# Two attention layers, one causal, each with a mixture-of-experts layer

A Trainium2 kernel in raw Bass, and a series of changes to it. Each change is traced through the code, then its result is given.

Each attention layer runs 32 sequences through a software pipeline in which the tensor, scalar and vector engines walk the same loop from `-AHEAD` to `B + 2`, gpsimd walks it to `B - 1`, and each handles several sequences at different stages in one iteration. The tensor engine computes scores three sequences ahead for the row maxima, turns the maxima, recomputes the scores transposed with the maximum subtracted, mixes the values, and turns and projects the output. The vector engine reduces, normalises and adds to `x_res`, the scalar engine takes exponentials and copies PSUM out, and gpsimd splits the maxima into two bf16 parts and masks. PSUM is divided by bank: `s_pair` takes two, `st_bank` three, and `o_bank`, `ot_bank` and `m_bank` one each. Counting semaphores order every hand-over, with wait values mostly derived from the sequence number.

## The inputs

The reference program's inputs, by name, type and shape:

~~~text
x: float32 [32, 128, 128]
ctx_1024: float32 [32, 128, 128]
L0_xattn_w_q: float32 [128, 128]
L0_xattn_b_q: float32 [128]
L0_xattn_w_k: float32 [128, 128]
L0_xattn_b_k: float32 [128]
L0_xattn_w_v: float32 [128, 128]
L0_xattn_b_v: float32 [128]
L0_xattn_w_o: float32 [128, 128]
L0_xattn_b_o: float32 [128]
L0_ffn_gate_w: float32 [8, 128]
L0_ffn_expert_w: float32 [8, 128, 128]
L1_xattn_Wq: float32 [128, 128]
L1_xattn_bq: float32 [128]
L1_xattn_Wk: float32 [128, 128]
L1_xattn_bk: float32 [128]
L1_xattn_Wv: float32 [128, 128]
L1_xattn_bv: float32 [128]
L1_xattn_Wo: float32 [128, 128]
L1_xattn_bo: float32 [128]
L1_ffn_router_w: float32 [128, 8]
L1_ffn_gate_proj: float32 [8, 128, 352]
L1_ffn_up_proj: float32 [8, 128, 352]
L1_ffn_down_proj: float32 [8, 352, 128]
~~~

## The kernel

This version passes the check below. Parts that the changes do not touch are left out, as marked.

~~~python
from contextlib import ExitStack
import concourse.bass as bass
from concourse import mybir
ALU = mybir.AluOpType
ACT = mybir.ActivationFunctionType
AX_X = mybir.AxisListType.X
F32 = mybir.dt.float32
BF16 = mybir.dt.bfloat16
FP16 = mybir.dt.float16
I32 = mybir.dt.int32
B = 32
T = 128
D = 128
H = 16
DH = D // H
G = 4
NG = B // G
GT = G * T
VW = DH + 1
H2 = H // 2
RUNS = ((0, 0, 3), (3, 0, 2), (5, 0, 1))
K_RUNS = ((0, 0, 3), (3, 1, 2), (5, 2, 1))
PROD = 6 * DH
HALF = 64
AHEAD = 3
QK_BUFS = 3
QK_IN = 16 * 4
STORED = 16 * len(RUNS)
C4 = 4
NC = H // C4
E = 8
F = 352
FCH = ((0, 128), (128, 128), (256, 96))
SLOTS = 2 * B + E
ROW = D + 2
LIST = B * T + T
PADS = 2 * E
SPARE = 2 * B * T
NEG = -1e30
EPS = 1e-5
def earlier(count):
    return max(count, 0) if isinstance(count, int) else count
class Group:
    def __init__(self, turn, p):
        self.turn, self.p, self.n = turn, p, turn * 2 + p
    def after(self):
        return Group(self.turn, 1) if self.p == 0 else Group(self.turn + 1, 0)
    def before(self):
        return Group(self.turn, 0) if self.p == 1 else Group(self.turn - 1, 1)
class Seq:
    def __init__(self, g, b):
        self.g, self.b, self.m, self.p, self.turn = g, b, g.n * G + b, b % 2, g.n * (G // 2) + b // 2
# ... lines 53 to 59 left out
def middle_groups(eng, body, count=NG):
    for n in range(1, count - 1):
        body(Group(n // 2, n % 2))
def seq(n):
    return 0 <= n < B
FIRST, LAST = Group(0, 0), Group(NG // 2 - 1, 1)
NQ = SLOTS // G
LAST_TILES = Group(NQ // 2 - 1, 1)
def build(nc, a, out):
    ctx = ExitStack()
    in_use = []
    def sem(name):
        in_use.append(nc.alloc_semaphore(name=name))
        return in_use[-1]
# ... lines 74 to 77 left out
    def scratch(name, shape, dt):
        return nc.dram_tensor(name, shape, dt, kind="Internal").ap()
    with ctx:
        def sb(name, shape, dt=F32, to=ctx):
            return to.enter_context(nc.sbuf_tensor(name, shape, dt))
        banks = ctx.enter_context(nc.psum_tensor("bank", [128, 8 * 512], F32))
# ... lines 84 to 88 left out
        ident = sb("ident", [128, 128])
        ident4 = sb("ident4", [128, 4, 128], BF16)
        future = sb("future", [128, 128], BF16)
        earlier_tokens = sb("earlier_tokens", [128, 128], BF16)
        all_tokens = sb("all_tokens", [128, 128], BF16)
# ... lines 94 to 105 left out
        minus_half, epsilon = sb("minus_half", [128, G]), sb("epsilon", [128, G])
        pool_cell, dve_cell = sb("pool_cell", [128, NC]), sb("dve_cell", [128, 1])
        rank = sb("expert_rank", [128, G, E])
        padding = sb("padding", [128, PADS, ROW])
# ... lines 110 to 114 left out
        early_in = [nc.alloc_semaphore(name=f"early_in{l}") for l in range(2)]
# ... lines 116 to 124 left out
        def prepare():
# ... lines 126 to 128 left out
            with ExitStack() as own, nc.Block() as block:
# ... lines 130 to 145 left out
                def _(sp):
                    for to, src in loads:
                        sp.dma_start(to, src, allow_slow_non_contiguous=True).then_inc(loaded, 16)
                    sp.wait_ge(loaded, 16 * len(loads))
                @block.gpsimd
                def _(pool):
                    pool.memset(ident[:], 0.0).then_inc(zeroed, 1)
                    pool.memset(ident4[:], 0.0).then_inc(zeroed, 1)
                    pool.memset(future[:], 0.0).then_inc(zeroed, 1)
                    pool.memset(pick[:], 0.0).then_inc(zeroed, 1)
                    pool.memset(earlier_tokens[:], 1.0).then_inc(zeroed, 1)
# ... lines 157 to 167 left out
                    pool.affine_select(out=ident[:], in_=ident[:], compare_op=ALU.not_equal, fill=1.0, base=0,
                                       pattern=[[-1, 128]], channel_multiplier=1).then_inc(made, 1)
                    pool.affine_select(out=ident4[:], in_=ident4[:], compare_op=ALU.not_equal, fill=1.0, base=0,
                                       pattern=[[0, 4], [-1, 128]], channel_multiplier=1).then_inc(made, 1)
                    pool.affine_select(out=future[:], in_=future[:], compare_op=ALU.is_ge, fill=NEG, base=0,
                                       pattern=[[1, 128]], channel_multiplier=-1).then_inc(made, 1)
                    pool.affine_select(out=earlier_tokens[:], in_=earlier_tokens[:], compare_op=ALU.is_gt, fill=0.0,
# ... lines 175 to 184 left out
                def _(pe):
                    pe.wait_ge(loaded, 16 * len(loads))
                    pe.wait_ge(made, 4)
                    for i in range(4):
                        pe.transpose(bank[0][:, i * D:(i + 1) * D], w_raw[i][:], ident[:])
                    for e in range(E):
                        pe.transpose(bank[1 + e // 4][:, e % 4 * D:(e % 4 + 1) * D], e_raw[:, e, :], ident[:])
                    pe.transpose(bank[3][:, 0:E], g_raw[:], ident[0:E, 0:E]).then_inc(turned, 1)
                @block.vector
                def _(dve):
                    dve.wait_ge(counted, 1)
                    dve.tensor_copy(tile_no[:], tile_no_i[:])
                    dve.wait_ge(loaded, 16 * len(loads))
                    for i, w in enumerate((wq, wk)):
                        dve.tensor_copy(w[1][:].rearrange("p (d h) -> p d h", d=DH),
                                        qk_raw[i][:].rearrange("p (h d) -> p d h", d=DH))
                    dve.wait_ge(turned, 1)
                    for i, w in enumerate((wq, wk)):
                        dve.tensor_copy(w[0][:].rearrange("p (d h) -> p d h", d=DH),
                                        bank[0][:, i * D:(i + 1) * D].rearrange("p (h d) -> p d h", d=DH))
                    for i, w in enumerate((wv, wo)):
                        dve.tensor_copy(w[0][:], bank[0][:, (i + 2) * D:(i + 3) * D])
                    for c in range(2):
                        dve.tensor_copy(expert0_w[:, 4 * c:4 * c + 4, :], bank[1 + c][:].rearrange("p (e d) -> p e d", e=4))
                    dve.tensor_copy(gate0_w[:], bank[3][:, 0:E]).then_inc(kept, 1)
# ... lines 210 to 236 left out
        def rows(x, g):
            return x[bass.ds(g.n * G, G)].rearrange("b t d -> t b d")
        def project():
            KEYS = 2
# ... lines 241 to 246 left out
            with ExitStack() as own, nc.Block() as block:
# ... lines 248 to 259 left out
                def _(sp):
# ... lines 261 to 278 left out
                    for n in range(NG):
                        if n + 3 < NG:
                            load(Group((n + 3) // 2, (n + 3) % 2))
                        store(Group(n // 2, n % 2))
                        if n >= 2 and n - 2 < QK_BUFS:
                            early(n - 2)
                    sp.wait_ge(filled, 16)
# ... lines 286 to 323 left out
                def _(act):
                    def keep(g):
                        act.wait_ge(c_turned, g.n + 1)
                        act.wait_ge(v_ps, earlier((g.n - 1) * 2))
                        act.copy(c_t[g.p][:], ct_bank[:]).then_inc(c_kept, 1)
                        act.wait_ge(x_turned, g.n + 1)
                        act.wait_ge(kq_ps, earlier((g.n - 1) * 3))
                        act.copy(x_t[g.p][:], xt_bank[:]).then_inc(x_kept, 1)
                    def first_parts(g):
                        for i, (_, b, _) in enumerate(items):
                            act.wait_ge(kq_ps, g.n * 3 + i + 1)
                            act.wait_ge(kq_out[g.p][i], earlier(g.turn * STORED))
                            act.activation(part(g, i, 0), kq_bank[i][:], ACT.Identity, bias=b[:]).then_inc(part0, 1)
                    def second_parts(g):
                        for i in range(3):
                            act.wait_ge(rest0, g.n * 3 + i + 1)
                            act.copy(part(g, i, 1), rest[i][:]).then_inc(part1, 1)
                    def body(g, last=False):
                        if not last:
                            keep(g.after())
                        first_parts(g)
                        second_parts(g)
                    keep(FIRST)
                    body(FIRST)
                    middle_groups(act, body)
                    body(LAST, last=True)
# ... lines 350 to 384 left out
                def _(pool):
                    def cut(g, i):
                        pool.wait_ge(part1, g.n * 3 + i + 1)
                        pool.wait_ge(kq_out[g.p][i], earlier(g.turn * STORED))
                        pool.tensor_tensor(part(g, i, 2), rest[i][:], part(g, i, 1), ALU.subtract
                                           ).then_inc(part2, 1)
                    row_rstd(pool, FIRST, ln)
                    row_rstd(pool, FIRST.after(), ln)
                    for n in range(NG):
                        g = Group(n // 2, n % 2)
                        if n + 2 < NG:
                            row_rstd(pool, g.after().after(), ln)
                        for i in range(3):
                            cut(g, i)
        def attention(l):
            causal = l == 1
            scale = DH ** -0.5
            s = lambda name: sem(f"a{l}_{name}")
            qk_in = [s(f"qk_in{p}") for p in range(QK_BUFS)]
            s_ps, max_s, hi_s, split_s, mt_ps, mt_s = s("s_ps"), s("max"), s("hi"), s("split"), s("mt_ps"), s("mt")
            st_ps, exp_s, masked_s, pv_s = s("st_ps"), s("exp"), s("masked"), s("pv")
            ot_s, ot_ps, rec_s, norm_s, on_ps, on_s = s("ot"), s("ot_ps"), s("rec"), s("norm"), s("on_ps"), s("on")
            y_ps, y_s, biased_s, zero_s = s("y_ps"), s("y"), s("biased"), s("zero")
            cleared = s("cleared")
            ready_s = masked_s if causal else exp_s
            PAIRS = NC // 2
            with ExitStack() as own, nc.Block() as block:
                neg_max = [sb(f"nm{l}{p}", [128, H], to=own) for p in range(2)]
                max_parts = [sb(f"mp{l}{p}", [128, 2, HALF], BF16, own) for p in range(2)]
                max_t = [sb(f"mt{l}{p}", [128, T], BF16, own) for p in range(3)]
                probs = [sb(f"pr{l}{c}", [128, C4 * T], to=own) for c in range(NC)]
                o_t = [sb(f"ot{l}{p}", [128, C4 * T], to=own) for p in range(2)]
                rec = [sb(f"rc{l}{p}", [128, H], to=own) for p in range(2)]
                o_n = [sb(f"on{l}{p}", [128, D], to=own) for p in range(2)]
                o_nt = [sb(f"ont{l}{p}", [128, T], to=own) for p in range(2)]
                s_pair, st_bank, o_bank, ot_bank, m_bank = banks[:, 0:1024], bank[2:5], bank[5], bank[6], bank[7]
                max_bank = m_bank[:, 0:T // 2].bitcast(BF16)
                def columns(n):
                    return (n // G) % QK_BUFS, slice(n % G * T, (n % G + 1) * T)
                def half(a, rows):
                    return slice(a * HALF, a * HALF + rows)
                @block.sync
                def _(sp):
                    def load(g):
                        sp.wait_ge(st_ps, (g - QK_BUFS + 1) * G * PAIRS)
                        for side in "kq":
                            load_side(sp, l, g, side, qk_in[g % QK_BUFS])
                    for g in range(QK_BUFS, NG):
                        load(g)
                    for g in range(NG - QK_BUFS, NG):
                        sp.wait_ge(qk_in[g % QK_BUFS], g // QK_BUFS * QK_IN)
                @block.tensor
                def _(pe):
                    def scores(n, u):
                        buf, t = columns(n)
                        if u == 0 and n % G == 0:
                            if n // G < QK_BUFS:
                                pe.wait_ge(early_in[l], QK_BUFS * QK_IN)
                            else:
                                pe.wait_ge(qk_in[buf], n // G // QK_BUFS * QK_IN)
                        pe.wait_ge(max_s, earlier(n * PAIRS + u))
                        if causal:
                            for a in range(2):
                                pe.matmul(s_pair[:, a * 512:(a + 1) * 512], future[:],
                                          ident4[:].rearrange("p a b -> p (a b)"), start=True, stop=False,
                                          skip_group_check=True)
                        for j in range(C4):
                            for a in range(2):
                                mm = pe.matmul(s_pair[:, (a * C4 + j) * T:(a * C4 + j + 1) * T],
                                               qq[buf][half(a, PROD), u * C4 + j, t], kk[buf][half(a, PROD), u * C4 + j, t],
                                               start=not causal, stop=True, skip_group_check=causal)
                        mm.then_inc(s_ps, 1)
                    def turn_maxima(n):
                        pe.wait_ge(split_s, n + 1)
                        pe.wait_ge(mt_s, n)
                        pe.wait_ge(y_s, earlier(n - 3))
                        pe.transpose(max_bank, max_parts[n % 2][:].rearrange("q a r -> q (a r)"), ident4[:, 0, :]).then_inc(mt_ps, 1)
                    def scores_t(n, u):
                        buf, t = columns(n)
                        if u == 0:
                            pe.wait_ge(mt_s, n + 1)
                        k = n * NC + u * 2
                        pe.wait_ge(exp_s, earlier(k - 1))
                        to = [st_bank[(k + a) % 3] for a in range(2)]
                        for j in range(C4):
                            for a in range(2):
                                pe.matmul(to[a][:, j * T:(j + 1) * T], kk[buf][half(a, PROD), u * C4 + j, t],
                                          qq[buf][half(a, PROD), u * C4 + j, t], start=True, stop=False, skip_group_check=True)
                            for a in range(2):
                                mm = pe.matmul(to[a][:, j * T:(j + 1) * T], pick[half(a, HALF), u * C4 + j, :],
                                               max_t[n % 3][half(a, HALF), :], start=False, stop=True, skip_group_check=True)
                        mm.then_inc(st_ps, 1)
                    def mix(n, c):
                        if c == 0:
                            pe.wait_ge(ot_s, n)
                        pe.wait_ge(ready_s, n * NC + c + 1)
                        for j in range(C4):
                            mm = pe.matmul(o_bank[32 * j:32 * j + VW, c * T:(c + 1) * T],
                                           values[l][:, n, c % 2 * H2 + c // 2 * C4 + j, :], probs[c][:, j * T:(j + 1) * T],
                                           start=True, stop=True)
                        mm.then_inc(pv_s, 1)
                    def turn_output(n):
                        pe.wait_ge(ot_s, n + 1)
                        pe.wait_ge(norm_s, n)
                        for c in range(NC):
                            to = c % 2 * PAIRS + c // 2
                            mm = pe.transpose(ot_bank[:, to * T:(to + 1) * T], o_t[n % 2][:, c * T:(c + 1) * T], ident[:])
                        mm.then_inc(ot_ps, 1)
                    def turn_normalised(n):
                        pe.wait_ge(norm_s, n + 1)
                        pe.wait_ge(mt_s, min(n + 4, B))
                        pe.wait_ge(y_s, n)
                        pe.transpose(m_bank[:, 0:T], o_n[n % 2][:], ident[:]).then_inc(on_ps, 1)
                    def project_out(n):
                        pe.wait_ge(on_s, n + 1)
                        pe.matmul(m_bank[:, 0:D], o_nt[n % 2][:], wo[l][:], start=True, stop=True).then_inc(y_ps, 1)
                    pe.wait_ge(zero_s, 1)
                    for n in range(-AHEAD, B + 3):
                        if seq(n + AHEAD):
                            scores(n + AHEAD, 0)
                        if seq(n):
                            scores_t(n, 0)
                        if seq(n + 1):
                            turn_maxima(n + 1)
                        if seq(n - 1):
                            mix(n - 1, 2)
                            mix(n - 1, 3)
                        if seq(n + AHEAD):
                            scores(n + AHEAD, 1)
                        if seq(n):
                            scores_t(n, 1)
                        if seq(n - 2):
                            turn_normalised(n - 2)
                        if seq(n - 1):
                            turn_output(n - 1)
                        if seq(n - 2):
                            project_out(n - 2)
                        if seq(n):
                            mix(n, 0)
                            mix(n, 1)
                @block.scalar
                def _(act):
                    def exponential(n, c):
                        act.wait_ge(st_ps, n * PAIRS + c // 2 + 1)
                        act.wait_ge(pv_s, earlier((n - 1) * NC + c + 1))
                        act.activation(probs[c][:], st_bank[(n * NC + c) % 3][:], ACT.Exp, scale=scale).then_inc(exp_s, 1)
                    def keep_output(n):
                        act.wait_ge(pv_s, (n + 1) * NC)
                        act.wait_ge(ot_ps, earlier(n - 1))
                        act.copy(o_t[n % 2][:], o_bank[:]).then_inc(ot_s, 1)
                    def keep_normalised(n):
                        act.wait_ge(on_ps, n + 1)
                        act.wait_ge(y_ps, earlier(n - 1))
                        act.copy(o_nt[n % 2][:], m_bank[:, 0:T]).then_inc(on_s, 1)
                    def keep_maxima(n):
                        act.wait_ge(mt_ps, n + 1)
                        act.wait_ge(st_ps, earlier((n - 2) * PAIRS))
                        act.copy(max_t[n % 3][:], max_bank).then_inc(mt_s, 1)
                    for n in range(-AHEAD, B + 3):
                        if seq(n):
                            exponential(n, 0)
                        if seq(n + 1):
                            keep_maxima(n + 1)
                        if seq(n):
                            exponential(n, 1)
                        if seq(n - 1):
                            keep_output(n - 1)
                        if seq(n - 2):
                            keep_normalised(n - 2)
                        if seq(n):
                            exponential(n, 2)
                            exponential(n, 3)
                @block.vector
                def _(dve):
                    def reduce_pair(n, u):
                        dve.wait_ge(s_ps, n * PAIRS + u + 1)
                        if u == 0:
                            dve.wait_ge(split_s, earlier(n - 1))
                        dve.tensor_reduce(neg_max[n % 2][:, u * 2 * C4:(u + 1) * 2 * C4],
                                          s_pair.rearrange("q (h k) -> q h k", k=T), AX_X, ALU.max,
                                          negate=True).then_inc(max_s, 1)
                    def normalise(n):
                        view = ot_bank.rearrange("q (h w) -> q h w", w=32)
                        dve.wait_ge(ot_ps, n + 1)
                        dve.reciprocal(rec[n % 2][:].unsqueeze(2), view[:, :, DH:VW]).then_inc(rec_s, 1)
                        dve.wait_ge(rec_s, n + 1)
                        dve.wait_ge(on_ps, earlier(n - 1))
                        dve.tensor_tensor(o_n[n % 2][:].rearrange("q (h d) -> q h d", d=DH), view[:, :, 0:DH],
                                          rec[n % 2][:].unsqueeze(2).broadcast_to([128, H, DH]), ALU.mult
                                          ).then_inc(norm_s, 1)
                    def add(n):
                        dve.wait_ge(y_ps, n + 1)
                        dve.wait_ge(biased_s, n // G + 1)
                        dve.tensor_tensor(x_res[:, n, :], m_bank[:, 0:D], x_res[:, n, :], ALU.add).then_inc(y_s, 1)
                    dve.memset(o_bank[:], 0.0).then_inc(zero_s, 1)
                    for n in range(-AHEAD, B + 3):
                        if seq(n - 3):
                            add(n - 3)
                        if seq(n + AHEAD):
                            reduce_pair(n + AHEAD, 0)
                        if seq(n - 2):
                            normalise(n - 2)
                        if seq(n + AHEAD):
                            reduce_pair(n + AHEAD, 1)
                @block.gpsimd
                def _(pool):
                    def bias(g):
                        x = x_res[:, g * G:(g + 1) * G, :]
                        pool.tensor_tensor(x, x, bo[l][:].unsqueeze(1).broadcast_to([128, G, D]), ALU.add).then_inc(biased_s, 1)
                    def mask(n, c):
                        pool.wait_ge(exp_s, n * NC + c + 1)
                        pool.affine_select(out=probs[c][:], in_=probs[c][:], compare_op=ALU.is_ge, fill=0.0, base=0,
                                           pattern=[[0, C4], [1, T]], channel_multiplier=-1).then_inc(masked_s, 1)
                    def split(n):
                        by_half = neg_max[n % 2][:].rearrange("q (u a j) -> q a u j", u=2, a=2)
                        high, low = (max_parts[n % 2][:, :, k * H2:(k + 1) * H2].rearrange("q a (u j) -> q a u j", u=2)
                                     for k in range(2))
                        pool.wait_ge(max_s, (n + 1) * PAIRS)
                        pool.wait_ge(mt_ps, earlier(n - 1))
                        pool.tensor_copy(high, by_half).then_inc(hi_s, 1)
                        pool.wait_ge(hi_s, n + 1)
                        pool.tensor_tensor(low, by_half, high, ALU.subtract).then_inc(split_s, 1)
                    for p in range(2):
                        pool.memset(max_parts[p][:], 0.0).then_inc(cleared, 1)
                    pool.wait_ge(cleared, 2)
                    for n in range(-AHEAD, B):
                        if causal and seq(n):
                            mask(n, 0)
                        if seq(n + 2):
                            split(n + 2)
                        if causal and seq(n):
                            for c in range(1, NC):
                                mask(n, c)
                        if seq(n) and n % G == 1:
                            bias(n // G)
        def experts0():
            s = lambda name: sem(f"e0_{name}")
            q_out = [s(f"q_out{p}") for p in range(2)]
            sum_s, turned, kept, sc_ps = s("sum"), s("turned"), s("kept"), s("sc_ps")
            top_s, tie_s, rank_s, best_s, hot_s = s("top"), s("tie"), s("rank"), s("best"), s("hot")
            hot_ps, chosen_s, y_ps, y_s, z_ps, z_s = s("hot_ps"), s("chosen"), s("y_ps"), s("y"), s("z_ps"), s("z")
            q_turned, q_kept, q_ps = s("q_turned"), s("q_kept"), s("q_ps")
            part0, rest0, part1, part2 = s("part0"), s("rest0"), s("part1"), s("part2")
            with ExitStack() as own, nc.Block() as block:
                two = lambda name, shape, dt=F32: [sb(f"e0{name}{p}", shape, dt, own) for p in range(2)]
                ln, q_ln = Norm("e0_ln", own), Norm("e0_qln", own)
                xn_t, q_t = (two(k, [128, G * D]) for k in ("xt", "qt"))
# ... lines 632 to 643 left out
                def _(sp):
                    def store_queries(g):
                        sp.wait_ge(part2, g.n + 1)
                        store_parts(sp, q_parts[g.n], parts[g.p], RUNS, q_out[g.p])
                    def early(g):
                        sp.wait_ge(q_out[g % 2], STORED * (g // 2 + 1))
                        load_side(sp, 1, g, "q", early_in[1])
                    for g in range(QK_BUFS):
                        load_side(sp, 1, g, "k", early_in[1])
                    for n in range(NG):
                        store_queries(Group(n // 2, n % 2))
                        if n >= 2 and n - 2 < QK_BUFS:
                            early(n - 2)
                    for p in range(2):
                        sp.wait_ge(q_out[p], STORED * (NG // 2))
                @block.gpsimd
                def _(pool):
                    def add_rows(g):
                        pool.wait_ge(ln.xn_s, g.n + 1)
                        pool.wait_ge(q_ln.xn_s, earlier(g.n - 1))
                        pool.tensor_tensor(x_flat(g), x_flat(g), ln.xn[g.p][:].rearrange("t g d -> t (g d)"), ALU.add
                                           ).then_inc(sum_s, 1)
                    def cut(g):
                        pool.wait_ge(part1, g.n + 1)
                        pool.tensor_tensor(parts[g.p][:, 2, :], rest[:], parts[g.p][:, 1, :], ALU.subtract).then_inc(part2, 1)
                    row_rstd(pool, FIRST, ln)
                    add_rows(FIRST)
                    row_rstd(pool, FIRST.after(), ln)
                    add_rows(FIRST.after())
                    def body(g, last=False):
                        if not last:
                            row_rstd(pool, g.after(), ln)
                        row_rstd(pool, g.before(), q_ln)
                        if not last:
                            add_rows(g.after())
                        cut(g.before())
                    middle_groups(pool, body)
                    body(LAST, last=True)
                    row_rstd(pool, LAST, q_ln)
                    cut(LAST)
                @block.vector
                def _(dve):
# ... lines 686 to 710 left out
                    def add(g):
                        dve.wait_ge(z_ps, g.n + 1)
                        dve.wait_ge(sum_s, g.n + 1)
                        dve.tensor_tensor(x_flat(g), z_bank[:], x_flat(g), ALU.add).then_inc(z_s, 1)
# ... lines 715 to 720 left out
                    def query_rest(g):
                        dve.wait_ge(part0, g.n + 1)
                        dve.wait_ge(part2, earlier(g.n))
                        dve.scalar_tensor_tensor(out=rest[:], in0=q_bank[:], scalar=bq[1][:], in1=parts[g.p][:, 0, :],
                                                 op0=ALU.add, op1=ALU.subtract).then_inc(rest0, 1)
                    def body(g, first=False, last=False):
                        choose(g, 0)
                        if not last:
                            stats(g.after())
                        choose(g, 1)
                        if not first:
                            add(g.before())
                        choose(g, 2)
                        if not first:
                            query_stats(g.before())
                        choose(g, 3)
                        if not last:
                            apply(g.after())
                        choose(g, 4)
                        if not first:
                            query_apply(g.before())
                        choose(g, 5)
                        choose(g, 6)
                        if not last:
                            route(g.after())
                        choose(g, 7)
                        if not first:
                            query_rest(g.before())
                    stats(FIRST)
# ... lines 750 to 759 left out
                def _(pe):
# ... lines 761 to 773 left out
                    def spread(g, e):
# ... lines 775 to 777 left out
                        for t in range(G):
                            mm = pe.matmul(hot_bank[e % 2][:, t * T:(t + 1) * T],
                                           hot[g.p][:, t, e:e + 1].broadcast_to([128, 128]), ident4[:, 0, :],
                                           start=True, stop=True)
                        mm.then_inc(hot_ps, 1)
                    def expert(g, e):
                        pe.wait_ge(chosen_s, g.n * E + e + 1)
                        if e == 0:
                            pe.wait_ge(y_s, earlier(g.n))
                        pe.matmul(y_bank[:], expert0_w[:, e, :], chosen[e % 2][:], start=(e == 0), stop=(e == E - 1)
                                  ).then_inc(y_ps, 1)
                    def turn_back(g):
                        pe.wait_ge(y_s, g.n + 1)
                        pe.wait_ge(z_s, earlier(g.n))
                        for t in range(G):
# ... lines 793 to 800 left out
                    def queries(g):
                        pe.wait_ge(q_kept, g.n + 1)
                        pe.wait_ge(rest0, earlier(g.n))
                        pe.matmul(q_bank[:], wq[1][:], q_t[g.p][:], start=True, stop=True).then_inc(q_ps, 1)
                    def body(g, first=False, last=False):
                        if first:
                            spread(g, 0)
# ... lines 808 to 810 left out
                        for e in range(E):
                            expert(g, e)
                            if e + 2 < E:
                                spread(g, e + 2)
                            if e == 3 and not last:
                                turn(g.after())
                            if e == 5 and not last:
                                score(g.after())
                            if e == 5 and not first:
                                turn_queries(g.before())
                            if e == 6 and not first:
                                queries(g.before())
                        if not last:
                            spread(g.after(), 0)
                            spread(g.after(), 1)
# ... lines 826 to 834 left out
                def _(act):
# ... lines 836 to 840 left out
                    def keep_sum(g):
                        act.wait_ge(y_ps, (g.n + 1) * E)
                        act.wait_ge(z_ps, earlier(g.n))
                        act.copy(y_t[:], y_bank[:]).then_inc(y_s, 1)
                    def query_parts(g):
                        act.wait_ge(q_ps, g.n + 1)
# ... lines 847 to 851 left out
                    def keep_queries(g):
                        act.wait_ge(q_turned, g.n + 1)
                        act.wait_ge(q_ps, earlier(g.n))
                        act.copy(q_t[g.p][:], qt_bank[:]).then_inc(q_kept, 1)
                    def body(g, first=False, last=False):
                        if not last:
                            keep_turned(g.after())
                        if not first:
                            keep_queries(g.before())
                            query_parts(g.before())
                        keep_sum(g)
                        if not first:
                            query_second(g.before())
                    keep_turned(FIRST)
# ... lines 866 to 882 left out
        def route_rows(router_w, gate_w, up_w, down_w, w_in, tile_expert, tile_row):
# ... lines 884 to 888 left out
            STEPS = 29
            SENT = 16 * 2 * G
            with ExitStack() as mine, nc.Block() as block:
# ... lines 892 to 895 left out
                GE = [128, G, E]
# ... lines 897 to 914 left out
                def _(pool):
                    def move(g):
# ... lines 917 to 921 left out
                        for i in range(2 * G):
                            pool.indirect_dma_start(
                                sorted_in[:], bass.IndirectOffsetOnAxis(ap=place_i[g.p][:, i:i + 1], axis=0),
                                row[g.p][:, i, :], None).then_inc(moved[g.p], 16)
                    def body(g, last=False):
                        if not last:
                            row_rstd(pool, g.after().after(), ln)
                        move(g)
# ... lines 930 to 980 left out
                def _(act):
# ... lines 982 to 985 left out
                    def lay_rows(g):
# ... lines 987 to 990 left out
                        act.copy(of_choice[:, :, 1, 0:D], ln.xn[g.p][:]).then_inc(copied_s, 1)
                    def exponential(g):
                        act.wait_ge(small, g.n * STEPS + 2)
                        act.activation(probs[:], shifted[:], ACT.Exp).then_inc(exp_s, 1)
                    def body(g):
                        exponential(g)
                        keep_turned(g.after())
                        lay_rows(g.after())
# ... lines 999 to 1007 left out
                    middle_groups(act, body)
                    exponential(LAST)
                    act.wait_ge(w_in["experts"], 16 * (2 + len(FCH)))
                @block.vector
                def _(dve):
# ... lines 1013 to 1025 left out
                    def route(g):
                        done[0] = g.n * STEPS
                        scores = sc_bank[g.p][:, 0:G * E].rearrange("t (g e) -> t g e", e=E)
                        dve.wait_ge(sc_ps, g.n + 1)
                        step(dve.tensor_reduce(top[:], scores, AX_X, ALU.max))
                        step(dve.tensor_tensor(shifted[:], scores, wide(top), ALU.subtract))
                        dve.wait_ge(exp_s, g.n + 1)
                        step(dve.tensor_reduce(total[:], probs[:], AX_X, ALU.add))
# ... lines 1034 to 1064 left out
                        dve.tensor_copy(place_i[g.p][:], place[:]).then_inc(placed_s, 1)
                    def body(g, last=False):
                        if not last:
                            stats(g.after().after())
                        route(g)
                        if not last:
                            apply(g.after().after())
                    dve.wait_ge(numbered, 2)
# ... lines 1073 to 1118 left out
        def run_experts(gate_w, up_w, down_w, tile_expert, tile_row):
# ... lines 1120 to 1124 left out
            with ExitStack() as mine, nc.Block() as block:
# ... lines 1126 to 1136 left out
                def _(sp):
                    def load(g):
                        sp.wait_ge(turned, earlier(g.n - 1))
                        sp.wait_ge(tags_s, earlier(g.n - 1))
                        for t in range(G):
                            at = sp.value_load(tile_row[0:1, bass.ds(g.n * G + t, 1)], min_val=0, max_val=E * LIST + E * T - T)
                            sp.dma_start(x_g[g.p][:, t, :], sorted_in[bass.ds(at, T)]).then_inc(x_in[g.p], 16)
                    all_groups(sp, load, NQ)
                @block.gpsimd
                def _(pool):
                    def send(q):
                        pool.wait_ge(begun, earlier(q.m - 1))
                        pool.wait_ge(y_s, q.m + 1)
                        pool.tensor_tensor(pool_cell[:, q.p:q.p + 1], epsilon[:, 0:1], epsilon[:, 0:1], ALU.mult
                                           ).then_inc(begun, 1)
                        pool.indirect_dma_start(
                            results[:], bass.IndirectOffsetOnAxis(ap=result[q.g.p][:, q.b:q.b + 1], axis=0),
                            y_g[q.p][:], None).then_inc(y_out[q.p], 16)
                    def body(g):
                        for t in range(G):
                            send(Seq(g, t))
                    all_groups(pool, body, NQ)
                    for p in range(2):
                        pool.wait_ge(y_out[p], 16 * (SLOTS // 2))
                @block.tensor
                def _(pe):
# ... lines 1163 to 1184 left out
                    def down(q, e):
                        pe.wait_ge(hidden_s, 2 * (q.m + 1))
                        pe.wait_ge(y_s, earlier(q.m - 1))
                        for f, (f0, fn) in enumerate(FCH):
                            mm = pe.matmul(y_bank[q.p][:, 0:D], acts_t[q.p][0:fn, f * T:(f + 1) * T],
                                           down_w[0:fn, bass.ds(e, 1), f, :].rearrange("f e d -> f (e d)"),
                                           start=(f == 0), stop=(f == len(FCH) - 1))
                        mm.then_inc(down_ps, 1)
                    def body(g, first=False, last=False):
                        experts = {}
                        for t in range(G):
# ... lines 1196 to 1212 left out
                def _(act):
# ... lines 1214 to 1227 left out
                    def keep_out(q):
# ... lines 1229 to 1232 left out
                        act.activation(y_g[q.p][:], y_bank[q.p][:, 0:D], ACT.Copy, scale=share[q.g.p][:, q.b:q.b + 1]
                                       ).then_inc(y_s, 1)
                    def body(g, first=False, last=False):
                        for t in range(G):
                            q = Seq(g, t)
# ... lines 1238 to 1252 left out
                def _(dve):
                    def activate(q):
                        dve.wait_ge(silu_s, q.m + 1)
                        dve.wait_ge(up_ps, q.m + 1)
                        dve.wait_ge(hidden_ps, earlier(q.m - 1))
                        dve.tensor_tensor(acts[q.p][:], up_bank[q.p][:, 0:F], silu[q.p][:], ALU.mult).then_inc(act_s, 1)
                    def keep_tags(g):
                        dve.wait_ge(x_in[g.p], (g.turn + 1) * 16 * G)
                        for p in range(2):
                            dve.wait_ge(y_out[p], earlier((g.n - 1) * 16 * (G // 2)))
                        dve.tensor_copy(share[g.p][:].unsqueeze(2), x_g[g.p][:, :, D:D + 1])
                        dve.tensor_copy(result[g.p][:].unsqueeze(2), x_g[g.p][:, :, D + 1:ROW].bitcast(I32)).then_inc(tags_s, 1)
                    def body(g, last=False):
                        for t in range(G):
                            activate(Seq(g, t))
                            if t == G - 1 and not last:
                                keep_tags(g.after())
                    keep_tags(FIRST)
                    body(FIRST)
                    middle_groups(dve, body, NQ)
                    body(LAST_TILES, last=True)
# ... lines 1274 to 1282 left out
                def _(sp):
                    def load(g):
                        sp.wait_ge(sum_s, earlier(g.n - 1))
                        sp.dma_start(y_g[g.p][:], rows(by_token, g)).then_inc(x_in[g.p], 16)
                    all_groups(sp, load)
                @block.scalar
                def _(act):
                    def store(g):
                        act.wait_ge(sum_s, g.n + 1)
                        act.dma_start(rows(x_dst, g), x_sum[g.p][:]).then_inc(x_out[g.p], 16)
                    all_groups(act, store)
                    for p in range(2):
                        act.wait_ge(x_out[p], 16 * (NG // 2))
                @block.vector
                def _(dve):
                    def add(g):
                        dve.wait_ge(x_in[g.p], (g.turn + 1) * 16)
                        dve.wait_ge(x_out[g.p], earlier(g.turn * 16))
                        dve.tensor_tensor(x_sum[g.p][:], x_res[:, g.n * G:(g.n + 1) * G, :], y_g[g.p][:, :, 0:D], ALU.add).then_inc(first_s, 1)
                        dve.wait_ge(first_s, g.n + 1)
                        dve.tensor_tensor(x_sum[g.p][:], x_sum[g.p][:], y_g[g.p][:, :, D:2 * D], ALU.add).then_inc(sum_s, 1)
                    all_groups(dve, add)
# ... lines 1305 to 1315 left out
INS = ["x", "ctx_1024",
# ... lines 1317 to 1320 left out
def kernel(**inputs):
# ... lines 1322 to 1326 left out
    for name in INS:
        arrays[name] = np.ascontiguousarray(inputs[name])
        aps[name] = nc.dram_tensor(name, arrays[name].shape, mybir.dt.from_np(arrays[name].dtype), kind="ExternalInput").ap()
    out = nc.dram_tensor("out", (B, T, D), F32, kind="ExternalOutput").ap()
# ... lines 1331 to 1334 left out
~~~

## The check

Each version is built for the chip and then run in the instruction-level simulator with its race detector on. The run must end, and the outputs must be finite and agree with the reference within bounds. A version can fail by a data race (a PSUM bank conflict among them), a semaphore race, a deadlock, NaN or inf, wrong values, a read of memory that it has not written, or a refusal by the build. The simulator fills memory that was never written with NaN and refuses most reads of bytes that still belong to an earlier tile.

## Change 1, to the kernel above

~~~diff
--- before.py
+++ after.py
@@ -457,7 +457,7 @@
                     def turn_maxima(n):
                         pe.wait_ge(split_s, n + 1)
                         pe.wait_ge(mt_s, n)
-                        pe.wait_ge(y_s, earlier(n - 3))
+                        pe.wait_ge(y_s, earlier(n - 4))
                         pe.transpose(max_bank, max_parts[n % 2][:].rearrange("q a r -> q (a r)"), ident4[:, 0, :]).then_inc(mt_ps, 1)
                     def scores_t(n, u):
                         buf, t = columns(n)
@@ -492,7 +492,7 @@
                         mm.then_inc(ot_ps, 1)
                     def turn_normalised(n):
                         pe.wait_ge(norm_s, n + 1)
-                        pe.wait_ge(mt_s, min(n + 4, B))
+                        pe.wait_ge(mt_s, min(n + 5, B))
                         pe.wait_ge(y_s, n)
                         pe.transpose(m_bank[:, 0:T], o_n[n % 2][:], ident[:]).then_inc(on_ps, 1)
                     def project_out(n):
@@ -504,8 +504,8 @@
                             scores(n + AHEAD, 0)
                         if seq(n):
                             scores_t(n, 0)
-                        if seq(n + 1):
-                            turn_maxima(n + 1)
+                        if seq(n + 2):
+                            turn_maxima(n + 2)
                         if seq(n - 1):
                             mix(n - 1, 2)
                             mix(n - 1, 3)
@@ -543,8 +543,8 @@
                     for n in range(-AHEAD, B + 3):
                         if seq(n):
                             exponential(n, 0)
-                        if seq(n + 1):
-                            keep_maxima(n + 1)
+                        if seq(n + 2):
+                            keep_maxima(n + 2)
                         if seq(n):
                             exponential(n, 1)
                         if seq(n - 1):
~~~

The change issues turn_maxima and keep_maxima one sequence further ahead, for n + 2 instead of n + 1, and shifts the y_s wait in turn_maxima and the mt_s wait in turn_normalised by one to match. Two things are to be checked: whether each use of m_bank is read before the next one writes it, and whether keep_maxima overwrites a max_t buffer only after its last scores_t read.

In iteration n the tensor queue writes `m_bank` in `turn_maxima(n + 2)`, `turn_normalised(n - 2)` and `project_out(n - 2)`. Before them stands `project_out(n - 3)`, read by `add(n - 3)`. Called with n + 2, `pe.wait_ge(y_s, earlier(n - 4))` asks for n - 2, the count that `add(n - 3)` leaves. `turn_normalised(n - 2)` asks `mt_s` for `min(n + 3, B)`, which `keep_maxima(n + 2)` supplies after copying `max_bank`. `project_out(n - 2)` waits for `on_s` n - 1, so `keep_normalised` has read. Nothing here needs later tensor work: `keep_maxima(n + 2)` follows only `exponential(n, 0)` in its scalar iteration, and `split(n + 2)` needs scores from the previous iteration and, when causal, `mask(n, 0)`. Both rest on `scores_t(n, 0)`, issued before `turn_maxima(n + 2)`.

`max_t` has three buffers, so `keep_maxima(n + 2)` replaces the maxima of sequence n - 1. Its wait `act.wait_ge(st_ps, earlier((n - 2) * PAIRS))` asks for 2n. At two increments a sequence, the 2n-th belongs to `scores_t(n - 1, 1)`, the last reader of that buffer. The overwrite follows the read.

Verdict: it passes the check.

Result: the version passed the check.

## Change 2, on top of change 1

~~~diff
--- before.py
+++ after.py
@@ -418,7 +418,7 @@
                 o_n = [sb(f"on{l}{p}", [128, D], to=own) for p in range(2)]
                 o_nt = [sb(f"ont{l}{p}", [128, T], to=own) for p in range(2)]
                 s_pair, st_bank, o_bank, ot_bank, m_bank = banks[:, 0:1024], bank[2:5], bank[5], bank[6], bank[7]
-                max_bank = m_bank[:, 0:T // 2].bitcast(BF16)
+                max_bank = ot_bank[:, 0:T // 2].bitcast(BF16)
                 def columns(n):
                     return (n // G) % QK_BUFS, slice(n % G * T, (n % G + 1) * T)
                 def half(a, rows):
@@ -443,21 +443,21 @@
                             else:
                                 pe.wait_ge(qk_in[buf], n // G // QK_BUFS * QK_IN)
                         pe.wait_ge(max_s, earlier(n * PAIRS + u))
-                        if causal:
-                            for a in range(2):
-                                pe.matmul(s_pair[:, a * 512:(a + 1) * 512], future[:],
-                                          ident4[:].rearrange("p a b -> p (a b)"), start=True, stop=False,
-                                          skip_group_check=True)
                         for j in range(C4):
                             for a in range(2):
                                 mm = pe.matmul(s_pair[:, (a * C4 + j) * T:(a * C4 + j + 1) * T],
                                                qq[buf][half(a, PROD), u * C4 + j, t], kk[buf][half(a, PROD), u * C4 + j, t],
-                                               start=not causal, stop=True, skip_group_check=causal)
+                                               start=True, stop=not causal, skip_group_check=causal)
+                        if causal:
+                            for a in range(2):
+                                mm = pe.matmul(s_pair[:, a * 512:(a + 1) * 512], future[:],
+                                               ident4[:].rearrange("p a b -> p (a b)"), start=False, stop=True,
+                                               skip_group_check=True)
                         mm.then_inc(s_ps, 1)
                     def turn_maxima(n):
                         pe.wait_ge(split_s, n + 1)
                         pe.wait_ge(mt_s, n)
-                        pe.wait_ge(y_s, earlier(n - 4))
+                        pe.wait_ge(norm_s, earlier(n - 3))
                         pe.transpose(max_bank, max_parts[n % 2][:].rearrange("q a r -> q (a r)"), ident4[:, 0, :]).then_inc(mt_ps, 1)
                     def scores_t(n, u):
                         buf, t = columns(n)
@@ -492,27 +492,27 @@
                         mm.then_inc(ot_ps, 1)
                     def turn_normalised(n):
                         pe.wait_ge(norm_s, n + 1)
-                        pe.wait_ge(mt_s, min(n + 5, B))
                         pe.wait_ge(y_s, n)
                         pe.transpose(m_bank[:, 0:T], o_n[n % 2][:], ident[:]).then_inc(on_ps, 1)
                     def project_out(n):
                         pe.wait_ge(on_s, n + 1)
                         pe.matmul(m_bank[:, 0:D], o_nt[n % 2][:], wo[l][:], start=True, stop=True).then_inc(y_ps, 1)
+                    def both_scores(n, u):
+                        if causal and seq(n):
+                            scores_t(n, u)
+                        if seq(n + AHEAD):
+                            scores(n + AHEAD, u)
+                        if not causal and seq(n):
+                            scores_t(n, u)
                     pe.wait_ge(zero_s, 1)
                     for n in range(-AHEAD, B + 3):
-                        if seq(n + AHEAD):
-                            scores(n + AHEAD, 0)
-                        if seq(n):
-                            scores_t(n, 0)
+                        both_scores(n, 0)
                         if seq(n + 2):
                             turn_maxima(n + 2)
                         if seq(n - 1):
                             mix(n - 1, 2)
                             mix(n - 1, 3)
-                        if seq(n + AHEAD):
-                            scores(n + AHEAD, 1)
-                        if seq(n):
-                            scores_t(n, 1)
+                        both_scores(n, 1)
                         if seq(n - 2):
                             turn_normalised(n - 2)
                         if seq(n - 1):
@@ -549,10 +549,11 @@
                             exponential(n, 1)
                         if seq(n - 1):
                             keep_output(n - 1)
+                        if seq(n):
+                            exponential(n, 2)
                         if seq(n - 2):
                             keep_normalised(n - 2)
                         if seq(n):
-                            exponential(n, 2)
                             exponential(n, 3)
                 @block.vector
                 def _(dve):
@@ -580,9 +581,11 @@
                     for n in range(-AHEAD, B + 3):
                         if seq(n - 3):
                             add(n - 3)
+                        if causal and seq(n - 2):
+                            normalise(n - 2)
                         if seq(n + AHEAD):
                             reduce_pair(n + AHEAD, 0)
-                        if seq(n - 2):
+                        if not causal and seq(n - 2):
                             normalise(n - 2)
                         if seq(n + AHEAD):
                             reduce_pair(n + AHEAD, 1)
@@ -608,12 +611,10 @@
                         pool.memset(max_parts[p][:], 0.0).then_inc(cleared, 1)
                     pool.wait_ge(cleared, 2)
                     for n in range(-AHEAD, B):
+                        if seq(n + AHEAD):
+                            split(n + AHEAD)
                         if causal and seq(n):
-                            mask(n, 0)
-                        if seq(n + 2):
-                            split(n + 2)
-                        if causal and seq(n):
-                            for c in range(1, NC):
+                            for c in range(NC):
                                 mask(n, c)
                         if seq(n) and n % G == 1:
                             bias(n // G)
~~~

The change moves max_bank into ot_bank with adjusted waits, adds the causal mask after the score products, and reorders calls on several engines. Two things are to be checked: whether the closing future matmul adds to all scores in s_pair given what each start=True clears, and whether keep_maxima has read max_bank before turn_output writes ot_bank.

In the causal layer each bank of `s_pair` takes four products with `start=True`, product j on columns 128j to 128j + 127. The Trainium skill's PSUM page says such a start clears the written bits of the whole bank, and a matmul without it overwrites where the bit is clear. After j = 3 only columns 384 to 511 are marked. The `future` matmul adds there and overwrites the rest with 0 or `NEG`, so three heads in four get a maximum of 0. `s_pair` feeds only `reduce_pair`; the maximum is a per-row shift in `scores_t`, and it cancels when `normalise` divides. Those heads compute a softmax without its maximum, finite in fp32 up to an exponent of 88.

`turn_maxima(n + 2)` waits for `norm_s` n - 1, so `normalise(n - 2)` has read `ot_bank`; the tensor work that this call needs is already issued. `turn_output(n - 1)` waits for `ot_s` n from `keep_output(n - 1)`. On ScalarE, strict FIFO by the same page, `keep_maxima(n + 2)` stands ahead of it, so `max_bank` has been read.

Verdict: it passes the check.

Result: the version passed the check.

## Change 3, on top of change 2

~~~diff
--- before.py
+++ after.py
@@ -486,6 +486,7 @@
                     def turn_output(n):
                         pe.wait_ge(ot_s, n + 1)
                         pe.wait_ge(norm_s, n)
+                        pe.wait_ge(mt_s, min(n + 4, B))
                         for c in range(NC):
                             to = c % 2 * PAIRS + c // 2
                             mm = pe.transpose(ot_bank[:, to * T:(to + 1) * T], o_t[n % 2][:, c * T:(c + 1) * T], ident[:])
@@ -581,11 +582,9 @@
                     for n in range(-AHEAD, B + 3):
                         if seq(n - 3):
                             add(n - 3)
-                        if causal and seq(n - 2):
-                            normalise(n - 2)
                         if seq(n + AHEAD):
                             reduce_pair(n + AHEAD, 0)
-                        if not causal and seq(n - 2):
+                        if seq(n - 2):
                             normalise(n - 2)
                         if seq(n + AHEAD):
                             reduce_pair(n + AHEAD, 1)
@@ -611,10 +610,12 @@
                         pool.memset(max_parts[p][:], 0.0).then_inc(cleared, 1)
                     pool.wait_ge(cleared, 2)
                     for n in range(-AHEAD, B):
-                        if seq(n + AHEAD):
-                            split(n + AHEAD)
                         if causal and seq(n):
-                            for c in range(NC):
+                            mask(n, 0)
+                        if seq(n + 2):
+                            split(n + 2)
+                        if causal and seq(n):
+                            for c in range(1, NC):
                                 mask(n, c)
                         if seq(n) and n % G == 1:
                             bias(n // G)
~~~

The change adds an mt_s wait to turn_output, places normalise after the first reduce_pair for both layers, and returns split to n + 2, behind mask(n, 0). Two things are to be checked: whether turn_maxima(n + 2) can get split_s and norm_s without waiting on later tensor work, and whether the mt_s count in turn_output is reached by keep_maxima calls that do not depend on it.

`turn_maxima(n + 2)` asks for `split_s` n + 3 and `norm_s` n - 1. `split(n + 2)` waits for `max_s` 2(n + 3), from `reduce_pair(n + 2, 1)` one iteration back, and for `mt_ps` n + 1, from `turn_maxima(n)` two back. In the causal layer `mask(n, 0)` stands before it and needs `exponential(n, 0)`, hence `scores_t(n, 0)`, which `both_scores(n, 0)` has issued. `normalise(n - 2)` needs `turn_output(n - 2)` from the previous iteration, and on the vector queue follows `reduce_pair(n + 3, 0)`. That needs `scores(n + 3, 0)`, also in `both_scores(n, 0)`, and `split_s` n + 2 from the previous gpsimd iteration. Everything required precedes `turn_maxima(n + 2)` on the tensor queue.

In iteration n, `turn_output(n - 1)` asks `mt_s` for `min(n + 3, B)`. The supplier is `keep_maxima(n + 2)`, whose `turn_maxima(n + 2)` stands earlier in the same tensor iteration. It waits for `st_ps` 2n, completed by sequence n - 1, and follows only `exponential(n, 0)` in its scalar iteration. Neither depends on `turn_output(n - 1)`, so the count arrives.

Verdict: it passes the check.

Result: the version passed the check.

## Change 4, on top of change 2

~~~diff
--- before.py
+++ after.py
@@ -486,6 +486,7 @@
                     def turn_output(n):
                         pe.wait_ge(ot_s, n + 1)
                         pe.wait_ge(norm_s, n)
+                        pe.wait_ge(mt_s, min(n + 4, B))
                         for c in range(NC):
                             to = c % 2 * PAIRS + c // 2
                             mm = pe.transpose(ot_bank[:, to * T:(to + 1) * T], o_t[n % 2][:, c * T:(c + 1) * T], ident[:])
@@ -554,6 +555,7 @@
                         if seq(n - 2):
                             keep_normalised(n - 2)
                         if seq(n):
+                            exponential(n, 2)
                             exponential(n, 3)
                 @block.vector
                 def _(dve):
~~~

The change adds an mt_s wait to turn_output and a call of exponential(n, 2) after keep_normalised(n - 2), keeping the call before it. Two things are to be checked: whether the mt_s count in turn_output is reached by keep_maxima calls that do not depend on it, and whether exp_s counts stay matched to the chunks that mask, mix and scores_t wait for.

In iteration n, `turn_output(n - 1)` asks `mt_s` for `min(n + 3, B)`. `turn_maxima(n + 2)` stands earlier in that tensor iteration, and `keep_maxima(n + 2)` follows only `exponential(n, 0)` in its scalar iteration. The count comes without `turn_output(n - 1)`.

For n = 0 no `keep_output` or `keep_normalised` runs, so `exponential(0, 2)` is issued twice in a row, both times into `probs[2]`. The second call waits for `st_ps` 2 and for `pv_s` at `earlier(-1)`, which is 0. The `st_ps` count comes from `scores_t(0, 1)`, which had waited for `exp_s` 1, so it proves that the scalar queue has finished only through `exponential(0, 0)`. No wait covers the first write of `probs[2]`, and the second write races with it. While the score bank is unchanged both write equal values, so this pair alone would not harm a chip.

The extra increments are a second fault. In the first layer `mix(0, 3)` waits for `exp_s` 4, now reached before `exponential(0, 3)` fills `probs[3]`. It belongs to tensor iteration 1, so the double write is met first.

Verdict: it fails with a data race.

Result: the version failed with a data race.

~~~text
RaceCondition: Single-core race (core 0)
WRITE(pr02) without proper synchronization with prior op WRITE(pr02) which is Activation instruction #70, but this WRITE is only synchronized with Activation instructions through #67.
Prior Instruction I-4063 : ACT Activation wait:S[a0_pv]>=0 out=[dt.float32@pr02_set:[[512, 128], [1, 512]]] in=[dt.float32@bank_set+2048:[[4096, 128], [1, 512]], 0, 0.3535533905932738, 0] func=ActivationFunctionType.Exp  update:S[a0_exp]++1
Current Instruction I-4066 : ACT Activation wait:S[a0_pv]>=0 out=[dt.float32@pr02_set:[[512, 128], [1, 512]]] in=[dt.float32@bank_set+2048:[[4096, 128], [1, 512]], 0, 0.3535533905932738, 0] func=ActivationFunctionType.Exp  update:S[a0_exp]++1
~~~
